# A change to a kernel

A Trainium2 kernel in raw Bass. Each change is traced through the code before it is run; then its result is given, and at the end why.

## The inputs

The reference program's inputs, by name, type and shape:

~~~text
x: float32 [4, 512, 512]
ctx_512: float32 [4, 512, 128]
L0_xattn_q_norm_w: float32 [512]
L0_xattn_k_norm_w: float32 [128]
L0_xattn_w_out: float32 [512, 512]
L0_ffn_W_router: float32 [512, 8]
L0_ffn_W_gate: float32 [512, 1376]
L0_ffn_W_up: float32 [512, 1376]
L0_ffn_W_down: float32 [1376, 512]
L0_ffn_sA_gate: float32 [512, 8]
L0_ffn_sB_gate: float32 [8, 1376]
L0_ffn_sA_up: float32 [512, 8]
L0_ffn_sB_up: float32 [8, 1376]
L0_ffn_sA_down: float32 [1376, 8]
L0_ffn_sB_down: float32 [8, 512]
L0_ffn_A_gate: float32 [8, 512, 8]
L0_ffn_B_gate: float32 [8, 8, 1376]
L0_ffn_A_up: float32 [8, 512, 8]
L0_ffn_B_up: float32 [8, 8, 1376]
L0_ffn_A_down: float32 [8, 1376, 8]
L0_ffn_B_down: float32 [8, 8, 512]
L0_ffn_expert_bias: float32 [8]
L1_xattn_W_k: float32 [128, 128]
L1_xattn_b_k: float32 [128]
L1_xattn_ln_gamma: float32 [512]
L1_xattn_ln_beta: float32 [512]
L1_ffn_router_w: float32 [64, 512]
L1_ffn_w_gate: float32 [64, 512, 192]
L1_ffn_w_up: float32 [64, 512, 192]
L1_ffn_w_down: float32 [64, 192, 512]
~~~

## The kernel

This version passes the check below. Parts that the changes do not touch are left out, as marked.

~~~python
import concourse.bass as bass
from concourse import mybir
F32 = mybir.dt.float32
F32R = mybir.dt.float32r
BF16 = mybir.dt.bfloat16
U32 = mybir.dt.uint32
ALU = mybir.AluOpType
ACT = mybir.ActivationFunctionType
AX = mybir.AxisListType.X
P = 128
B, T, C = 4, 512, 512
NT = T // P
KC = C // P
H, G = 16, 4
HPG = H // G
HD = C // H
CKV = G * HD
ROT = HD // 2
# ... lines 19 to 21 left out
NF = -(-DFF // P)
PJ = E0 + 2 * LR
# ... lines 24 to 26 left out
WCOLS = WAD + LR
E1, K1, F1, CAP = 64, 8, 192, 128
FH = F1 // 2
NTOK = B * T
ROWS = NTOK + P
HROW = C + E1
EPS_LN, EPS_RMS, EPS_SIM = 1e-5, 1e-5, 1e-6
class Chain:
    def __init__(self, engine, sem, per, base=0):
        self.engine, self.sem, self.per, self.base, self.n = engine, sem, per, base, 0
    def __call__(self, instruction):
        self.n += 1
        instruction.then_inc(self.sem, 1)
        self.engine.wait_ge(self.sem, self.base + self.n)
    def end(self):
        assert self.n == self.per, (self.sem, self.n, self.per)
def build(nc, x, ctx_in, w, out, hx):
    place = {"at": 16896}
    def sb(name, shape, dt=F32):
        size = 1
        for s in shape[1:]:
            size *= s
        size = -(-size * mybir.dt.size(dt) // 32) * 32
        t = nc.alloc_sbuf_tensor_at(name, shape, dt, offset=place["at"])
        place["at"] += size
        assert place["at"] <= 229344, (name, place["at"])
        return t
# ... lines 54 to 56 left out
    def bank(i, a=0, b=512, parts=P):
        return PS[0:parts, i * 512 + a:i * 512 + b]
    ident = sb("ident", [P, P])
    identb = sb("identb", [P, P], BF16)
    mask_qk = sb("mask_qk", [P, P], BF16)
    mask_kq = sb("mask_kq", [P, P], BF16)
# ... lines 63 to 69 stand in the diff
    mhalf = sb("mhalf", [P, 8])
    IDX = sb("IDX", [P, E1], U32)
    part3_base = place["at"]
    blockmask = sb("blockmask", [P, NT, P])
    sel = sb("sel", [P, HPG, P], F32R)
    cosw = sb("cosw", [P, NT, C])
    sinw = sb("sinw", [P, NT, C])
    cosk = sb("cosk", [P, NT, CKV])
    sink = sb("sink", [P, NT, CKV])
    woH = sb("woH", [P, KC, C], F32R)
    woL = sb("woL", [P, KC, C], F32R)
    acH = sb("acH", [P, KC, PJ], F32R)
    acL = sb("acL", [P, KC, PJ], F32R)
    bdH = sb("bdH", [LR, C], F32R)
    bdL = sb("bdL", [LR, C], F32R)
    wk = sb("wk", [CKV, CKV])
    bk_col = sb("bk_col", [P, 1])
    bk_row = sb("bk_row", [P, CKV])
# ... lines 88 to 90 left out
    rw = sb("rw", [P, KC, E1])
    X = sb("X", [P, NT, C])
    XIN = sb("XIN", [P, NT, C])
    CTX = sb("CTX", [P, NT, CKV])
    KVT = sb("KVT", [P, T])
    KV = sb("KV", [P, NT, CKV])
# ... lines 97 to 111 stand in the diff
    QST = [sb(f"QST{n}", [P, T], F32R) for n in range(HPG)]
    NM = sb("NM", [P, NT * HPG])
    NM2 = sb("NM2", [P, P])
# ... lines 115 to 118 left out
    RDB = sb("RDB", [P, NT * HPG, HD])
    PT = sb("PT", [P, 10, P * HPG])
    OT = sb("OT", [P, G, T])
    pt_at = [0, 4, 7, 9]
# ... lines 123 to 130 stand in the diff
    WRAW = [sb(f"WRAW{s}", [P, WCOLS]) for s in range(2)]
    WHI = [sb(f"WHI{s}", [P, WCOLS], F32R) for s in range(2)]
    WLO = [sb(f"WLO{s}", [P, WCOLS], F32R) for s in range(2)]
# ... lines 134 to 137 left out
    PA = sb("PA", [P, NT, PJ])
    LG = sb("LG", [P, NT, 2, LR])
# ... lines 140 to 160 left out
    wq_bc = sb("wq_bc", [P, C])
    wkn_bc = sb("wkn_bc", [P, CKV])
    cq = sb("cq", [P, NT, HD])
    sq = sb("sq", [P, NT, HD])
    ck = sb("ck", [P, NT, HD])
    sk = sb("sk", [P, NT, HD])
    wo_raw = sb("wo_raw", [P, KC, C])
    ac_raw = sb("ac_raw", [P, KC, PJ])
    bd_raw = sb("bd_raw", [LR, C])
    sel_raw = sb("sel_raw", [P, HPG, P])
    ZR = sb("ZR", [P, HROW])
    def cols(g, width, at=0, n=None):
        n = width if n is None else n
        return slice(g * width + at, g * width + at + n) if isinstance(g, int) else bass.ds(g * width + at, n)
    def row(g):
        return slice(g, g + 1) if isinstance(g, int) else bass.ds(g, 1)
    def rows(ap, n):
# ... lines 178 to 185 stand in the diff
             "xn_ready xT_ps xT_hi xT_lo pj_ps pa_ready sig_ready lg_ready lx_ps lx_hi lx_lo "
             "wg_hi wg_lo wd_hi wd_lo gate_ps up_ps sil_ready hid_ready hh_ready hl_ready dn_ps ha_ps "
             "ld_ready ld_ps ld_hi ld_lo ffn_ps x2_ready "
             "xn3_ready xT3_ps xT3_sb o1_ps o1_sb sim_ps y_ready e_ready x3_ready "
             "xn4_ready xT4_ps xT4_sb lgt_ps lgt_max lgt_exp mk_ready mk_ps key_ready "
             "hx_stored out_stored dve_step pool_step g_dve g_pool list_dve").split()
    S = {n: sem(n) for n in names}
    w_loaded = [sem("w_loaded0"), sem("w_loaded1")]
# ... lines 194 to 197 left out
    n_loads = [0]
    with nc.Block() as block:
        @block.sync
# ... lines 201 to 207 stand in the diff
            for dst, src in loads:
                n = len(src.shape)
                sp.dma_start(dst[(slice(None),) * n], src).then_inc(setup_loaded, 16)
            sp.dma_start(bk_col[:, :], w["bk"].rearrange("(p a) -> p a", a=1)).then_inc(setup_loaded, 16)
            for dst, src, n in ((bk_row, w["bk"], CKV), (gam, w["gamma"], T), (bet, w["beta"], T),
                                (ebias, w["ebias"], E0), (wq_bc, w["wq"], C), (wkn_bc, w["wkn"], CKV)):
                sp.dma_start(dst[:, :], bcast(src, n)).then_inc(setup_loaded, 16)
            n_loads[0] = len(loads) + 7
            sp.wait_ge(setup_dve, 3)
            sp.dma_start(hx[NTOK:ROWS, :], ZR[:, :]).then_inc(dummy_rows, 16)
            sp.dma_start(out[NTOK:ROWS, :], ZR[:, 0:C]).then_inc(dummy_rows, 16)
            sp.wait_ge(dummy_rows, 32)
        @block.vector
        def _(dve):
            step = Chain(dve, setup_dve, None)
            step(dve.memset(ZR[:, :], 0.0))
            step(dve.memset(zrow[:, :], 0.0))
            step(dve.memset(mhalf[:, :], -0.5))
            step(dve.memset(V8[:, :, :], 0.0))
            for n in range(HPG):
                c0 = n * P + (n * HD + P // 2) % P
# ... lines 229 to 257 left out
        def _(act):
            act.wait_ge(setup_loaded, 16 * n_loads[0])
            for dst, src in ((woH, wo_raw), (acH, ac_raw), (sel, sel_raw)):
                act.activation(dst[:, :, :], src[:, :, :], ACT.Copy).then_inc(setup_act, 1)
            act.activation(bdH[:, :], bd_raw[:, :], ACT.Copy).then_inc(setup_act, 1)
    DVE_B, POOL_B, ACT_B, DVE_G, POOL_G = KSTEPS["dve"], KSTEPS["pool"], KSTEPS["act"], KSTEPS["g_dve"], KSTEPS["g_pool"]
    def batch_start(engine, b):
        for name in ("end_sp", "end_pool", "end_act", "end_dve", "end_pe"):
            engine.wait_ge(S[name], 1 + b)
    def alone(engine, name):
        engine.sem_inc(S["alone_" + name], 1)
    def list_round(dve, n, c):
        step = Chain(dve, S["list_dve"], 6, n * 6)
        for h in range(2):
            src, dst = KEYS[h], KEYS[1 - h]
            alone(dve, "dve")
            step(dve.max(next8[:, :], src[:, :]))
            alone(dve, "dve")
            step(dve.match_replace(dst[:, :], next8[:, :], src[:, :], -1.0))
            step(dve.tensor_copy(LST[:, bass.ds(16 * c + 8 * h, 8)], next8[:, :]))
        step.end()
    MAX_UNITS = [(3, 0, 2, 0, 512), (3, 2, 2, 1024, 512), (2, 0, 2, 0, 512), (2, 2, 2, 1024, 512),
                 (1, 0, 4, 0, 256), (0, 0, 4, 1024, 128)]
    PROB_UNITS = [(0, n, 1) for n in range(HPG)] + [(1, n, 1) for n in range(HPG)] + [(2, 0, 2), (2, 2, 2), (3, 0, 4)]
    MU, PU = len(MAX_UNITS), len(PROB_UNITS)
# ... lines 283 to 294 stand in the diff
                    sp.wait_ge(S["wd_hi"], 1 + b * NF + f - 1)
# ... lines 296 to 303 stand in the diff
                load_w(NF - 1, 0)
                sp.wait_ge(S["key_ready"], 1 + b + 1)
                alone(sp, "sp")
                sp.dma_start(rows(hx[bass.ds(b * T, T), :], NT), HN[:, :, :]).then_inc(S["hx_stored"], 16)
                sp.dma_start(rows(out[bass.ds(b * T, T), :], NT), X[:, :, :]).then_inc(S["out_stored"], 16)
                sp.wait_ge(S["hx_stored"], 16 * (b + 1))
                sp.wait_ge(S["out_stored"], 16 * (b + 1))
                sp.sem_inc(S["end_sp"], 1)
# ... lines 312 to 330 stand in the diff
                    pool.wait_ge(S["stack_T"], 1 + 5 * gi)
                    kin = KR[:, :, cols(g, HD)].unsqueeze(2).broadcast_to([P, NT, 2, HD])
                    ks = KS[:, :, :].rearrange("p t (r s d) -> p t r s d", r=2, s=2)
                    alone(pool, "pool")
                    gstep(pool.tensor_copy(ks[:, :, :, 0, :].bitcast(F32R), kin))
                    alone(pool, "pool")
                    pool.tensor_tensor(ks[:, :, :, 1, :], kin, ks[:, :, :, 0, :], ALU.subtract).then_inc(S["stack_ready"], 1)
                    for n in range(HPG):
                        qin = QR[:, :, cols(g, P, n * HD, HD)].unsqueeze(2).broadcast_to([P, NT, 2, HD])
                        qs = QS[n][:, :, :].rearrange("p t (s r d) -> p t s r d", r=2, s=2)
                        gstep(pool.tensor_copy(qs[:, :, 0, :, :].bitcast(F32R), qin))
                        alone(pool, "pool")
                        pool.tensor_tensor(qs[:, :, 1, :, :], qin, qs[:, :, 0, :, :], ALU.subtract).then_inc(S["stack_ready"], 1)
                    gstep.end()
                def values(gi, g):
                    pool.wait_ge(S["pv_ps"], 1 + gi)
                    alone(pool, "pool")
                    diagonal = V8[:, :, :].rearrange("p t (n c) -> p t n c", c=P + HD)[:, :, :, 0:HD]
                    pool.tensor_copy(diagonal, CTX[:, :, cols(g, HD)].unsqueeze(2).broadcast_to(
                        [P, NT, HPG, HD])).then_inc(S["v_ready"], 1)
                def split_output(gi, g):
                    pool.wait_ge(S["o_ready"], 1 + gi + 1)
                    alone(pool, "pool")
                    pool.tensor_copy(OTH[:, row(g), :], OT[:, row(g), :]).then_inc(S["oT_hi"], 1)
                    pool.wait_ge(S["oT_hi"], 1 + gi + 1)
# ... lines 356 to 361 stand in the diff
                alone(pool, "pool")
                with pool.Fori(0, G - 2) as g:
                    stacks(b * G + g + 2, g + 2)
                    values(b * G + g + 1, g + 1)
                    split_output(b * G + g, g)
                values(b * G + G - 1, G - 1)
# ... lines 368 to 374 stand in the diff
                    hid_split(slot)
                def hid_split(slot):
                    alone(pool, "pool")
                    pool.tensor_copy(HH[slot][:, :], HID[:, :]).then_inc(S["hh_ready"], 1)
                def hidden_tail(f, slot):
                    pool.wait_ge(S["hh_ready"], 1 + b * NF + f + 1)
                    pool.tensor_tensor(HL[slot][:, :], HID[:, :], HH[slot][:, :], ALU.subtract).then_inc(S["hl_ready"], 1)
                pool.wait_ge(S["hid_ready"], 1 + b * NF + 1)
# ... lines 383 to 404 stand in the diff
                    for item, dst in ((0, KST), (1, QST[0]), (3, QST[2])):
                        act.wait_ge(S["stack_T"], 1 + 5 * gi + item + 1)
                        act.activation(dst[:, :], bank(item), ACT.Copy).then_inc(S["stack_sb_a"], 1)
                def probabilities(gi):
                    for u, (j, n0, nh) in enumerate(PROB_UNITS):
                        act.wait_ge(S["st_ps"], 1 + PU * gi + u + 1)
                        act.activation(PTj(j)[:, n0:n0 + nh, :], bank(4 + u % 2, 0, nh * (NT - j) * P).rearrange(
                            "p (n q) -> p n q", n=nh), ACT.Exp).then_inc(S["pt_ready"], 1)
                def unload(gi):
# ... lines 414 to 416 left out
                    act.activation(SUMS[hi, :], PS[hi, 6 * 512:7 * 512], ACT.Copy).then_inc(S["sums_sb"], 1)
                    act.activation(SUMS[lo, :], PS[lo, 7 * 512:8 * 512], ACT.Copy).then_inc(S["sums_sb"], 1)
                    act.wait_ge(S["o_ready"], 1 + gi)
                    act.activation(UN[lo, :], PS[lo, 6 * 512:7 * 512], ACT.Copy).then_inc(S["out_sb"], 1)
                    act.activation(UN[hi, :], PS[hi, 7 * 512:8 * 512], ACT.Copy).then_inc(S["out_sb"], 1)
                stacks(b * G)
                with act.Fori(0, G - 1) as g:
# ... lines 424 to 429 left out
                for t in range(NT):
                    act.wait_ge(S["xT_ps"], 1 + NT * b + t + 1)
                    act.activation(XTH[:, :, t * P:(t + 1) * P], bank(4 + t).rearrange("p (k q) -> p k q", k=KC),
                                   ACT.Copy).then_inc(S["xT_hi"], 1)
# ... lines 434 to 436 left out
                def wg_hi(f, slot, loads):
                    act.wait_ge(w_loaded[slot], 16 * loads)
                    act.activation(WHI[slot][:, 0:WD], WRAW[slot][:, 0:WD], ACT.Copy).then_inc(S["wg_hi"], 1)
                def wd_hi(slot):
                    act.activation(WHI[slot][:, WD:WCOLS], WRAW[slot][:, WD:WCOLS], ACT.Copy).then_inc(S["wd_hi"], 1)
# ... lines 442 to 454 left out
                for h in range(2):
                    act.wait_ge(S["lx_ps"], 1 + 2 * b + h + 1)
                    act.activation(LXH[:, h, :], bank(6 + h, parts=LR), ACT.Copy).then_inc(S["lx_hi"], 1)
# ... lines 458 to 464 left out
                act.activation(LDH[:, :], bank(3, parts=LR), ACT.Copy).then_inc(S["ld_hi"], 1)
                for t in range(NT):
                    act.wait_ge(S["xT3_ps"], 1 + NT * b + t + 1)
                    act.activation(XTF[:, :, t * P:(t + 1) * P], bank(t).rearrange("p (k q) -> p k q", k=KC),
                                   ACT.Copy).then_inc(S["xT3_sb"], 1)
                act.wait_ge(S["o1_ps"], 1 + b + 1)
                act.activation(OT1[:, :], bank(4), ACT.Copy, scale=float(C) ** -0.5).then_inc(S["o1_sb"], 1)
# ... lines 472 to 475 left out
                for t in range(NT):
                    act.wait_ge(S["xT4_ps"], 1 + NT * b + t + 1)
                    act.activation(XTF[:, :, t * P:(t + 1) * P], bank(4 + t).rearrange("p (k q) -> p k q", k=KC),
                                   ACT.Copy).then_inc(S["xT4_sb"], 1)
# ... lines 480 to 482 left out
                act.sem_inc(S["end_act"], 1)
        @block.vector
# ... lines 485 to 500 stand in the diff
                        alone(dve, "dve")
# ... lines 502 to 545 stand in the diff
                    "kv_dve", b + 1)
                step(dve.memset(NM2[:, :], 0.0))
                alone(dve, "dve")
                def maxima(gi):
                    for i, (item, bk, dst) in enumerate(((2, 2, QST[1]), (4, 5, QST[3]))):
                        dve.wait_ge(S["stack_T"], 1 + 5 * gi + item + 1)
                        sig(dve.tensor_copy(dst[:, :], bank(bk)), "stack_sb_d", 2 * gi + i + 1)
                    for i, (t, n0, nh, at, width) in enumerate(MAX_UNITS):
                        dve.wait_ge(S["s_ps"], 1 + MU * gi + i + 1)
                        src = PS[:, at:at + nh * width].rearrange("p (n k) -> p n k", n=nh)[:, :, 0:(t + 1) * P]
                        sig(dve.tensor_reduce(NM[:, t * HPG + n0:t * HPG + n0 + nh], src, AX, ALU.max, negate=True),
# ... lines 557 to 559 left out
                    sig(dve.tensor_tensor(NM2[:, 32:48], NM[:, :], NM2[:, 0:16], ALU.subtract), "nm_ready", gi + 1)
                    dve.wait_ge(S["mt_ps"], 1 + gi + 1)
                    sig(dve.tensor_tensor(RM[:, :].rearrange("p (t q) -> p t q", t=NT),
                                          bank(3, 0, P).unsqueeze(1).broadcast_to([P, NT, P]), blockmask[:, :, :],
                                          ALU.mult), "rm_ready", gi + 1)
# ... lines 565 to 592 left out
                    sig(dve.tensor_tensor(X[:, t, :], bank(2 + t), XIN[:, t, :], ALU.add), "x1_ready", NT * b + t + 1)
# ... lines 594 to 599 left out
                for i in range(2):
                    dve.wait_ge(S["pj_ps"], 1 + 2 * b + i + 1)
                    ins = dve.tensor_copy(PA[:, 2 * i:2 * i + 2, :],
# ... lines 603 to 633 left out
                for t in range(NT):
                    ins = dve.tensor_tensor(LG[:, t, :, :], PA[:, t, E0:PJ].rearrange("p (h r) -> p h r", h=2),
                                            WX[:, t, :].unsqueeze(1).broadcast_to([P, 2, LR]), ALU.mult)
                    if t < NT - 1:
                        step(ins)
                    else:
                        sig(ins, "lg_ready", b + 1)
                def w_rest(n, slot, a, z, hi, lo):
                    dve.wait_ge(S[hi], 1 + b * NF + n + 1)
                    sig(dve.tensor_tensor(WLO[slot][:, a:z], WRAW[slot][:, a:z], WHI[slot][:, a:z], ALU.subtract),
                        lo, b * NF + n + 1)
                def chunk(f, slot, last=False):
                    if not last:
# ... lines 647 to 651 left out
                    sig(dve.tensor_tensor(HID[:, :], SIL[:, :], bank(1), ALU.mult), "hid_ready", b * NF + f + 1)
                w_rest(0, 0, 0, WD, "wg_hi", "wg_lo")
                for h in range(2):
                    dve.wait_ge(S["lx_hi"], 1 + 2 * b + h + 1)
                    sig(dve.tensor_tensor(LXL[:, h, :], bank(6 + h, parts=LR), LXH[:, h, :], ALU.subtract),
# ... lines 657 to 668 stand in the diff
                                      WX[:, :, :], ALU.mult), "ld_ready", b + 1)
                dve.wait_ge(S["ld_hi"], 1 + b + 1)
                sig(dve.tensor_tensor(LDL[:, :], bank(3, parts=LR), LDH[:, :], ALU.subtract), "ld_lo", b + 1)
                for t in range(NT):
                    dve.wait_ge(S["ffn_ps"], 1 + NT * b + t + 1)
                    sig(dve.tensor_tensor(X[:, t, :], bank(4 + t), X[:, t, :], ALU.add), "x2_ready", NT * b + t + 1)
                layer_norm(X, XN, EPS_LN, "xn3_ready")
                for t in range(NT):
                    dve.wait_ge(S["sim_ps"], 1 + NT * b + t + 1)
# ... lines 678 to 684 stand in the diff
                                           ALU.subtract, ALU.mult))
                    step(dve.tensor_tensor(Y[:, t, :], Y[:, t, :], gam[:, :], ALU.mult))
                    step(dve.tensor_tensor(Y[:, t, :], Y[:, t, :], bet[:, :], ALU.add))
                    sig(dve.tensor_reduce(nmx[:, t:t + 1], Y[:, t, :], AX, ALU.max, negate=True),
                        "y_ready", NT * b + t + 1)
                for t in range(NT):
                    dve.wait_ge(S["e_ready"], 1 + NT * b + t + 1)
                    step(dve.reciprocal(sm[2][:, t:t + 1], ssum[:, t:t + 1]))
                    sig(dve.scalar_tensor_tensor(out=X[:, t, :], in0=Y[:, t, :], scalar=sm[2][:, t:t + 1],
                                                 in1=X[:, t, :], op0=ALU.mult, op1=ALU.add),
                        "x3_ready", NT * b + t + 1)
                layer_norm(X, HN, EPS_LN, "xn4_ready")
                dve.wait_ge(S["lgt_ps"], 1 + b + 1)
                lg = bank(0, 0, NT * E1).rearrange("p (t e) -> p t e", t=NT)
                step(dve.tensor_reduce(sm[2][:, :], lg, AX, ALU.max))
                sig(dve.tensor_tensor(SC[:, :, :], lg, sm[2][:, :].unsqueeze(2).broadcast_to([P, NT, E1]),
                                      ALU.subtract), "lgt_max", b + 1)
                dve.wait_ge(S["lgt_exp"], 1 + b + 1)
                step(dve.tensor_reduce(sm[2][:, :], SC[:, :, :], AX, ALU.add))
                step(dve.reciprocal(sm[3][:, :], sm[2][:, :]))
                step(dve.tensor_tensor(SC[:, :, :], SC[:, :, :], sm[3][:, :].unsqueeze(2).broadcast_to([P, NT, E1]),
                                       ALU.mult))
                for t in range(NT):
                    alone(dve, "dve")
                    step(dve.max(t8[:, t, :], SC[:, t, :]))
                    alone(dve, "dve")
                    step(dve.match_replace(SR[:, t, :], t8[:, t, :], SC[:, t, :], -1.0))
                sig(dve.tensor_scalar(MK[:, :, :], SR[:, :, :], 0.0, None, ALU.is_lt), "mk_ready", b + 1)
                step(dve.tensor_tensor(SR[:, :, :], MK[:, :, :], SC[:, :, :], ALU.mult))
                step(dve.tensor_reduce(sm[2][:, :], SR[:, :, :], AX, ALU.add))
                step(dve.tensor_scalar(sm[3][:, :], sm[2][:, :], 1e-20, None, ALU.add))
# ... lines 716 to 723 stand in the diff
        @block.tensor
        def _(pe):
            def three(dst, a, b_, first, last, **kw):
                pe.matmul(dst, a[0], b_[0], start=first, stop=False, **kw)
                pe.matmul(dst, a[0], b_[1], start=False, stop=False, **kw)
                return pe.matmul(dst, a[1], b_[0], start=False, stop=last, **kw)
            with pe.Fori(0, B) as b:
                batch_start(pe, b)
                pe.wait_ge(S["ctx_loaded"], 16 * (b + 1))
                for t in range(NT):
# ... lines 734 to 740 stand in the diff
                                   start=True, stop=True)
                mm.then_inc(S["kv_ps"], 1)
                pe.wait_ge(S["kv_act"], 1 + b + 1)
                pe.wait_ge(S["kv_dve"], 1 + b + 1)
# ... lines 745 to 751 left out
                def max_unit(gi, i):
                    t, n0, nh, at, width = MAX_UNITS[i]
# ... lines 754 to 756 left out
                    for n in range(nh):
# ... lines 758 to 763 left out
                def prob_unit(gi, u, parts="scores maxima"):
                    j, n0, nh = PROB_UNITS[u]
# ... lines 766 to 780 left out
                def times_v(gi, *units):
                    for u in units:
                        j, n0, nh = PROB_UNITS[u]
                        if u == 0:
                            pe.wait_ge(S["v_ready"], 1 + gi + 1)
# ... lines 786 to 984 left out
                pe.sem_inc(S["end_pe"], 1)
# ... lines 986 to 1013 left out
    with nc.Block() as block:
        @block.sync
        def _(sp):
# ... lines 1017 to 1023 left out
            with sp.Fori(1, E1 // NW) as i:
                for s in range(NW):
                    sp.wait_ge(M["y_ps"], 1 + i * NW + s + 1 - NW)
                    alone(sp, "sp")
                    sp.wait_ge(w1_loaded[s], 16 * i)
                    sp.wait_ge(w2_loaded[s], 16 * i)
# ... lines 1030 to 1032 left out
        def _(pool):
            def gather(e, s):
                alone(pool, "pool")
                pool.tensor_copy(IDX1[s][:, :], IDX[:, bass.ds(e, 1)]).then_inc(M["idx"], 1)
# ... lines 1037 to 1065 left out
            pool.wait_ge(scattered, 16 * E1)
        @block.tensor
        def _(pe):
            def rows_T(e, s, r):
                pe.wait_ge(gathered[s], 16 * (r + 1))
                pe.wait_ge(M["xgt_sb"], 1 + e - 1 if not isinstance(e, int) or e > 1 else 1)
# ... lines 1072 to 1074 left out
            def gate_up(e, s, r):
                pe.wait_ge(w1_loaded[s], 16 * (r + 1))
                pe.wait_ge(M["xgt_sb"], 1 + e + 1)
                pe.wait_ge(M["hm"], 1 + e - 1 if not isinstance(e, int) or e > 1 else 1)
# ... lines 1079 to 1097 left out
            pe.transpose(bank(0, 0, E1), LST[:, :], ident[0:E1, 0:E1]).then_inc(lst_ps, 1)
# ... lines 1099 to 1102 left out
            def expert(e, s, r):
                last = isinstance(e, int) and e == E1 - 1
# ... lines 1105 to 1113 left out
        def _(act):
            def rows_T(e, u):
                act.wait_ge(M["xgt_ps"], 1 + e + 1)
                act.wait_ge(M["gu_ps"], 1 + e - 1 if not isinstance(e, int) or e > 1 else 1)
                act.activation(XGT[u][:, :, :], bank(u).rearrange("p (k q) -> p k q", k=KC),
                               ACT.Copy).then_inc(M["xgt_sb"], 1)
            def silu(e, u):
                act.wait_ge(M["gu_ps"], 1 + e + 1)
                act.wait_ge(M["hm"], 1 + e - 1 if not isinstance(e, int) or e > 1 else 1)
                act.activation(SL[u][:, :], bank(2 + u, 0, F1), ACT.Silu).then_inc(M["sil"], 1)
            def down(e, s):
# ... lines 1125 to 1127 left out
                act.activation(YE[s % 4][:, :], bank(6 + s % 2), ACT.Copy).then_inc(M["y_sb"], 1)
# ... lines 1129 to 1141 left out
        def _(dve):
            dve.tensor_copy(KEYS[0][:, 0:CAP], LST[:, :]).then_inc(lst_ready, 1)
# ... lines 1144 to 1148 left out
            dve.wait_ge(S["list_dve"], 6 * (done + CAP // 16))
# ... lines 1150 to 1158 left out
            dve.tensor_scalar(IDX[:, :], LT[:, :], dummy[:, 0:1], None, ALU.add).then_inc(idx_ready, 1)
            def gated(e, s, r):
                u = s % 2
                dve.wait_ge(M["hm"], 1 + e - 1 if not isinstance(e, int) or e > 1 else 1)
                dve.tensor_copy(WC[u][:, :], XG[s][:, bass.ds(C + e, 1)]).then_inc(M["wc"], 1)
                dve.wait_ge(M["wc"], 1 + e + 1)
                dve.wait_ge(M["sil"], 1 + e + 1)
                dve.scalar_tensor_tensor(out=HM[u][:, :], in0=SL[u][:, :], scalar=WC[u][:, 0:1],
                                         in1=bank(2 + u, F1, 2 * F1), op0=ALU.mult,
                                         op1=ALU.mult).then_inc(M["hm"], 1)
            def hidden_T(e, u):
                dve.wait_ge(M["hmt_ps"], 1 + e + 1)
                dve.wait_ge(M["y_ps"], 1 + e - 1 if not isinstance(e, int) or e > 1 else 1)
                dve.tensor_copy(HMT[u][:, :, :], bank(4 + u, 0, 2 * P, parts=FH).rearrange(
# ... lines 1173 to 1175 left out
            def expert(e, s, r):
                hidden_T(e - 1, (s - 1) % 2)
                dve.wait_ge(gathered[s], 16 * (r + 1))
# ... lines 1179 to 1186 stand in the diff
    c = {}
    c["ident"] = np.eye(P, dtype=np.float32)
    bf = mybir.dt.np(BF16)
    c["identb"] = np.eye(P).astype(bf)
    later = p[None, :] > p[:, None]
    c["mask_qk"] = np.where(later, -1e30, 0.0).astype(bf)
    c["mask_kq"] = np.where(later.T, -1e30, 0.0).astype(bf)
    c["iota8"] = np.tile(np.arange(E0, dtype=np.float32), (P, 1))
    c["dummy"] = (NTOK + p).astype(np.float32)[:, None]
    c["revt"] = np.tile(2 * NTOK - np.arange(NTOK, dtype=np.float32), (E1, 1))
    r = p % 32
    live = (r < NT * HPG) & (p < 64)
    c["blockmask"] = ((r[:, None] // HPG == np.arange(NT)) & live[:, None]).astype(np.float32)[:, :, None] * np.ones(
        (1, 1, P), np.float32)
    c["sel"] = ((r[:, None] % HPG == np.arange(HPG)) & live[:, None]).astype(np.float32)[:, :, None] * np.ones(
        (1, 1, P), np.float32)
    inv = (np.float32(1.0) / np.float32(10000.0) ** (np.arange(0, HD, 2, dtype=np.float32) / np.float32(HD)))
    fr = np.outer(np.arange(T, dtype=np.float32), inv.astype(np.float32)).astype(np.float32)
    emb = np.concatenate([fr, fr], -1)
    cos, sin = np.cos(emb.astype(np.float64)), np.sin(emb.astype(np.float64))
# ... lines 1207 to 1211 left out
def lay_out(i):
# ... lines 1213 to 1221 left out
    o["bdown"] = np.ascontiguousarray(rowsb(a["L0_ffn_sB_down"], a["L0_ffn_B_down"]))
    st = np.zeros((NF, P, WCOLS), np.float32)
    bg, bu = rowsb(a["L0_ffn_sB_gate"], a["L0_ffn_B_gate"]), rowsb(a["L0_ffn_sB_up"], a["L0_ffn_B_up"])
    ad = np.concatenate([a["L0_ffn_sA_down"], ex(a["L0_ffn_A_down"])], 1)
    for f in range(NF):
# ... lines 1227 to 1231 left out
        st[f, 0:n, WD:WD + C] = a["L0_ffn_W_down"][f0:f1]
# ... lines 1233 to 1235 left out
    o["ffn"] = st.reshape(NF * P, WCOLS)
    o["wk"] = np.ascontiguousarray(a["L1_xattn_W_k"].T)
    o["rw"] = kp(a["L1_ffn_router_w"].T)
    o["bk"], o["gamma"], o["beta"] = a["L1_xattn_b_k"], a["L1_xattn_ln_gamma"], a["L1_xattn_ln_beta"]
    o["ebias"], o["wq"], o["wkn"] = a["L0_ffn_expert_bias"], a["L0_xattn_q_norm_w"], a["L0_xattn_k_norm_w"]
    gu = np.concatenate([a["L1_ffn_w_gate"], a["L1_ffn_w_up"]], 2)
# ... lines 1242 to 1249 stand in the diff
    import concourse.bacc as bacc
    from concourse.bass_utils import run_bass_kernel_spmd as run
    nc = bacc.Bacc("TRN2", target_bir_lowering=False, num_devices=1)
    arrays = {"in_" + k: np.ascontiguousarray(v) for k, v in {**lay_out(inputs), **shape_constants()}.items()}
    ap = {k[3:]: nc.dram_tensor(k, v.shape, mybir.dt.from_np(v.dtype), kind="ExternalInput").ap()
          for k, v in arrays.items()}
    out = nc.dram_tensor("out", (ROWS, C), F32, kind="ExternalOutput").ap()
    hx = nc.dram_tensor("hx", (ROWS, HROW), F32, kind="Internal").ap()
    build(nc, ap["x"], ap["ctx"], ap, out, hx)
    r = run(nc, [arrays], core_ids=[0])
    return r.results[0]["out"][0:NTOK].reshape(B, T, C)
~~~

## The check

Each version is built for the chip and then run in the instruction-level simulator with its race detector on. The run must end, and the outputs must be finite and agree with the reference within bounds. A version can fail by a data race, a semaphore race, a deadlock, NaN or inf, wrong values, a read of memory that it has not written, or a refusal by the build. The simulator fills memory that was never written with NaN and refuses most reads of bytes that still belong to an earlier tile. The race detector takes semaphore waits and drains, with what follows from them, as order. Queue order serves between TensorE's matmuls and transposes, except in the row-tile case below; on another engine it does not order a compute instruction's write after an earlier compute instruction's read, whatever the distance. It also counts as data races, when nothing orders them, two engines on one PSUM bank and 32-partition quadrant, reads included; two matmuls from different row tiles of one tiling mode into one bank and quadrant; and two Pool instructions in which different Q7 cores both read or both write the same 16 partitions, the cores being counted from each operand's start partition. A wait on an engine's compute instruction covers its earlier compute instructions. Most reads of SBUF or PSUM bytes last written under another tensor's name are refused, padding included.

## Change 1, to the kernel above

~~~diff
--- before.py
+++ after.py
@@ -63,7 +63,7 @@
     zrow = sb("zrow", [1, 512], BF16)
     iota8 = sb("iota8", [P, E0])
     dummy = sb("dummy", [P, 1])
-    revt = sb("revt", [E1, NTOK])
+    revt = sb("revt", [E1, T])
     KEYS = [sb(f"KEYS{i}", [E1, CAP + T]) for i in range(2)]
     LST = sb("LST", [E1, CAP])
     next8 = sb("next8", [E1, 8])
@@ -97,15 +97,18 @@
     V8 = sb("V8", [P, NT, HPG * (P + HD)])
     ST6 = sb("ST6", [P, NT, 6])
     MV = sb("MV", [P, NT, 2])
-    CST6 = sb("CST6", [P, NT, 6])
-    CMV = sb("CMV", [P, NT, 2])
     sm = [sb(f"sm{i}", [P, NT]) for i in range(6)]
     XN = sb("XN", [P, NT, C])
+    QR = sb("QR", [P, NT, C])
+    KR = sb("KR", [P, NT, CKV])
+    FST6 = sb("FST6", [P, 2 * NT, 6])
+    FMV = sb("FMV", [P, 2 * NT, 2])
+    fvar, finv = sb("fvar", [P, 2 * NT]), sb("finv", [P, 2 * NT])
+    fvar2, fscale, fms = sb("fvar2", [P, NT]), sb("fscale", [P, NT]), sb("fms", [P, NT])
+    XW, QA, QB = XN[:, 0, :], XN[:, 1, :], XN[:, 2, :]
     region = place["at"]
     OTH = sb("OTH", [P, KC, T], F32R)
     OTL = sb("OTL", [P, KC, T], F32R)
-    QR = sb("QR", [P, NT, C])
-    KR = sb("KR", [P, NT, CKV])
     KS = sb("KS", [P, NT, P])
     QS = [sb(f"QS{n}", [P, NT, P]) for n in range(HPG)]
     KST = sb("KST", [P, T], F32R)
@@ -123,8 +126,6 @@
     def PTj(j):
         return PT[:, pt_at[j]:pt_at[j] + NT - j, :].rearrange("p a b -> p (a b)").rearrange(
             "p (n q) -> p n q", n=HPG)
-    QA = PT[:, 0:4, :]
-    QB = PT[:, 4:8, :]
     place["at"] = region
     XTH = sb("XTH", [P, KC, T], F32R)
     XTL = sb("XTL", [P, KC, T], F32R)
@@ -178,8 +179,8 @@
         return ap.rearrange("(t p) c -> p t c", p=P)
     def bcast(ap, n):
         return ap.rearrange("(a n) -> a n", a=1).broadcast_to([P, n])
-    names = ("x_loaded ctx_loaded end_sp end_pool end_act end_dve end_pe alone_dve alone_pool alone_pe alone_sp "
-             "qab_ready q_ready k_pre norm_in norm_out ctxT_ps ctxT_sb kv_ps kv_act kv_dve "
+    names = ("x_loaded ctx_loaded rev_loaded f_in f_out f_dve end_sp end_pool end_act end_dve end_pe alone_dve alone_pool alone_pe alone_sp "
+             "qab_ready q_ready k_ready norm_in norm_out ctxT_ps ctxT_sb kv_ps kv_act kv_dve "
              "stack_ready stack_T stack_sb_a stack_sb_d v_ready s_ps s_max nm_ready mt_ps rm_ready "
              "st_ps pt_ready pv_ps sums_sb out_sb sums_T sums_inv inv_ps o_ready "
              "oT_ps oT_hi oT_lo op_ps x1_ready "
@@ -201,7 +202,7 @@
         def _(sp):
             loads = [(ident, w["ident"]), (identb, w["identb"]), (mask_qk, w["mask_qk"]),
                      (mask_kq, w["mask_kq"]), (iota8, w["iota8"]), (dummy, w["dummy"]),
-                     (revt, w["revt"]), (blockmask, w["blockmask"]), (sel_raw, w["sel"]),
+                     (blockmask, w["blockmask"]), (sel_raw, w["sel"]),
                      (cq, w["cos_q"]), (sq, w["sin_q"]), (ck, w["cos_k"]), (sk, w["sin_k"]),
                      (wo_raw, w["wo"]), (ac_raw, w["acat"]), (bd_raw, w["bdown"]),
                      (wk, w["wk"]), (rw, w["rw"])]
@@ -283,12 +284,25 @@
     with nc.Block() as block:
         @block.sync
         def _(sp):
+            def load_batch(b):
+                ctx_rows, x_rows = ((ap[b * T:(b + 1) * T, :] if isinstance(b, int) else ap[bass.ds(b * T, T), :])
+                                    for ap in (ctx_in, x))
+                sp.dma_start(CTX[:, :, :], rows(ctx_rows, NT)).then_inc(S["ctx_loaded"], 16)
+                sp.dma_start(XIN[:, :, :], rows(x_rows, NT)).then_inc(S["x_loaded"], 16)
+            load_batch(0)
             with sp.Fori(0, B) as b:
                 batch_start(sp, b)
                 alone(sp, "sp")
-                sp.dma_start(CTX[:, :, :], rows(ctx_in[bass.ds(b * T, T), :], NT)).then_inc(S["ctx_loaded"], 16)
-                sp.dma_start(XIN[:, :, :], rows(x[bass.ds(b * T, T), :], NT)).then_inc(S["x_loaded"], 16)
+                sp.wait_ge(S["v_ready"], 1 + G * (b + 1))
+                alone(sp, "sp")
+                sp.wait_ge(S["kv_ps"], 1 + b + 1)
+                alone(sp, "sp")
                 sp.wait_ge(S["x1_ready"], 1 + NT * (b + 1))
+                alone(sp, "sp")
+                sp.dma_start(WRAW[0][:, :], w["ffn"][0:P, :]).then_inc(w_loaded[0], 16)
+                sp.dma_start(WRAW[1][:, :], w["ffn"][P:2 * P, :]).then_inc(w_loaded[1], 16)
+                load_batch(b + 1)
+                sp.dma_start(revt[:, :], w["revt"][:, bass.ds(b * T, T)]).then_inc(S["rev_loaded"], 16)
                 def load_w(f, slot):
                     sp.wait_ge(S["wg_hi"], 1 + b * NF + f - 1)
                     sp.wait_ge(S["wg_lo"], 1 + b * NF + f - 1)
@@ -296,8 +310,6 @@
                     sp.wait_ge(S["wd_lo"], 1 + b * NF + f - 1)
                     alone(sp, "sp")
                     sp.dma_start(WRAW[slot][:, :], w["ffn"][bass.ds(f * P, P), :]).then_inc(w_loaded[slot], 16)
-                sp.dma_start(WRAW[0][:, :], w["ffn"][0:P, :]).then_inc(w_loaded[0], 16)
-                sp.dma_start(WRAW[1][:, :], w["ffn"][P:2 * P, :]).then_inc(w_loaded[1], 16)
                 with sp.Fori(1, NF // 2) as i:
                     load_w(2 * i, 0)
                     load_w(2 * i + 1, 1)
@@ -312,19 +324,28 @@
         @block.gpsimd
         def _(pool):
             step = Chain(pool, S["pool_step"], POOL_B)
+            def front_power(fb, n):
+                pool.wait_ge(S["f_in"], 1 + 2 * fb + n)
+                if n == 1:
+                    ins = pool.tensor_tensor(finv[:, :], fvar[:, :], mhalf[:, :], ALU.pow)
+                else:
+                    ins = pool.tensor_tensor(fms[:, :], fvar2[:, :], mhalf[:, 0:NT], ALU.pow)
+                ins.then_inc(S["f_out"], 1)
+            def front_q(fb, t):
+                pool.wait_ge(S["qab_ready"], 1 + NT * fb + t + 1)
+                if not isinstance(t, int):
+                    alone(pool, "pool")
+                pool.tensor_tensor(QR[:, row(t), :], QA.unsqueeze(1), QB.unsqueeze(1), ALU.add).then_inc(S["q_ready"], 1)
+            front_power(0, 1)
+            front_power(0, 2)
+            for t in range(NT):
+                front_q(0, t)
             with pool.Fori(0, B) as b:
                 step.base, step.n = b * POOL_B, 0
                 batch_start(pool, b)
-                def power(i, n):
-                    pool.wait_ge(S["norm_in"], 1 + 7 * b + n)
+                def power(n):
+                    pool.wait_ge(S["norm_in"], 1 + 4 * b + n)
                     pool.tensor_tensor(sm[1][:, :], sm[0][:, :], mhalf[:, 0:NT], ALU.pow).then_inc(S["norm_out"], 1)
-                for n in range(1, 4):
-                    power(0, n)
-                for t in range(NT):
-                    pool.wait_ge(S["qab_ready"], 1 + NT * b + t + 1)
-                    pool.tensor_tensor(QR[:, t, :], QA[:, t, :], QB[:, t, :], ALU.add).then_inc(S["q_ready"], 1)
-                pool.wait_ge(S["q_ready"], 1 + NT * (b + 1))
-                pool.wait_ge(S["k_pre"], 1 + b + 1)
                 gstep = Chain(pool, S["g_pool"], POOL_G)
                 def stacks(gi, g):
                     gstep.base, gstep.n = gi * POOL_G, 0
@@ -356,6 +377,8 @@
                     alone(pool, "pool")
                     pool.tensor_tensor(OTL[:, row(g), :], OT[:, row(g), :], OTH[:, row(g), :],
                                        ALU.subtract).then_inc(S["oT_lo"], 1)
+                pool.wait_ge(S["q_ready"], 1 + NT * (b + 1))
+                pool.wait_ge(S["k_ready"], 1 + b + 1)
                 stacks(b * G, 0)
                 values(b * G, 0)
                 stacks(b * G + 1, 1)
@@ -368,7 +391,7 @@
                 split_output(b * G + G - 2, G - 2)
                 split_output(b * G + G - 1, G - 1)
                 pool.wait_ge(S["oT_lo"], 1 + G * (b + 1))
-                power(0, 4)
+                power(1)
                 def hidden(f, slot):
                     pool.wait_ge(S["hid_ready"], 1 + b * NF + f + 1)
                     pool.wait_ge(S["dn_ps"], 1 + b * NF + f - 1)
@@ -383,22 +406,29 @@
                 pool.wait_ge(S["dn_ps"], 1 + b * NF)
                 hid_split(0)
                 hidden_tail(0, 0)
+                front_power(b + 1, 1)
+                front_power(b + 1, 2)
                 alone(pool, "pool")
-                with pool.Fori(0, NF // 2) as i:
+                with pool.Fori(0, NF // 2 - 1) as i:
                     for d in (1, 2):
                         hidden(2 * i + d, d % 2)
                         hidden_tail(2 * i + d, d % 2)
-                power(0, 5)
-                power(0, 6)
-                power(0, 7)
-                pool.wait_ge(S["norm_out"], 1 + 7 * (b + 1))
+                        if d == 1:
+                            front_q(b + 1, i)
+                for f in (NF - 2, NF - 1):
+                    hidden(f, f % 2)
+                    hidden_tail(f, f % 2)
+                power(2)
+                power(3)
+                power(4)
+                pool.wait_ge(S["norm_out"], 1 + 4 * (b + 1))
                 pool.sem_inc(S["end_pool"], 1)
         @block.scalar
         def _(act):
             with act.Fori(0, B) as b:
                 batch_start(act, b)
                 act.wait_ge(S["ctxT_ps"], 1 + b + 1)
-                act.activation(XN[:, 0, :], bank(0), ACT.Copy).then_inc(S["ctxT_sb"], 1)
+                act.activation(XN[:, 3, :], bank(0), ACT.Copy).then_inc(S["ctxT_sb"], 1)
                 act.wait_ge(S["kv_ps"], 1 + b + 1)
                 act.activation(KVT[:, :], bank(1), ACT.Identity, bias=bk_col[:, 0:1]).then_inc(S["kv_act"], 1)
                 def stacks(gi):
@@ -485,16 +515,75 @@
         def _(dve):
             step = Chain(dve, S["dve_step"], DVE_B)
             gstep = Chain(dve, S["g_dve"], DVE_G)
+            fstep = Chain(dve, S["f_dve"], KSTEPS["f_dve"])
+            def sig(instruction, name, value):
+                instruction.then_inc(S[name], 1)
+                dve.wait_ge(S[name], 1 + value)
+            def front_norms(fb):
+                fstep.base, fstep.n = fb * KSTEPS["f_dve"], 0
+                dve.wait_ge(S["ctx_loaded"], 16 * (fb + 1))
+                dve.wait_ge(S["x_loaded"], 16 * (fb + 1))
+                alone(dve, "dve")
+                for i in range(2 * NT):
+                    ins = dve.bn_stats(FST6[:, i, :], CTX[:, i, :] if i < NT else XIN[:, i - NT, :])
+                    if i < 2 * NT - 1:
+                        ins.then_inc(S["f_dve"], 1)
+                        fstep.n += 1
+                    else:
+                        fstep(ins)
+                for i in range(2 * NT):
+                    alone(dve, "dve")
+                    ins = dve.bn_aggr(FMV[:, i, :], FST6[:, i, :])
+                    if i < 2 * NT - 1:
+                        ins.then_inc(S["f_dve"], 1)
+                        fstep.n += 1
+                    else:
+                        fstep(ins)
+                fstep(dve.tensor_tensor(fscale[:, :], FMV[:, 0:NT, 0], FMV[:, 0:NT, 0], ALU.mult))
+                fstep(dve.tensor_tensor(fscale[:, :], fscale[:, :], FMV[:, 0:NT, 1], ALU.add))
+                fstep(dve.tensor_scalar(fvar[:, 0:NT], fscale[:, :], EPS_RMS, None, ALU.add))
+                sig(dve.tensor_scalar(fvar[:, NT:2 * NT], FMV[:, NT:2 * NT, 1], EPS_LN, None, ALU.add),
+                    "f_in", 2 * fb + 1)
+                dve.wait_ge(S["f_out"], 1 + 2 * fb + 1)
+                fstep(dve.tensor_tensor(fscale[:, :], finv[:, NT:2 * NT], finv[:, NT:2 * NT], ALU.mult))
+                fstep(dve.tensor_tensor(fscale[:, :], fscale[:, :], FMV[:, NT:2 * NT, 1], ALU.mult))
+                sig(dve.tensor_scalar(fvar2[:, :], fscale[:, :], EPS_RMS, None, ALU.add), "f_in", 2 * fb + 2)
+                dve.wait_ge(S["f_out"], 1 + 2 * fb + 2)
+                fstep(dve.tensor_tensor(fscale[:, :], finv[:, NT:2 * NT], fms[:, :], ALU.mult))
+            def rotary(xm, qa, qb, tab_c, tab_s, last):
+                hv = lambda ap, a, z: ap.rearrange("p (h d) -> p h d", d=HD)[:, :, a:z]
+                fstep(dve.tensor_tensor(qa, xm, tab_c, ALU.mult))
+                fstep(dve.tensor_tensor(hv(qb, 0, ROT), hv(xm, ROT, HD), hv(tab_s, 0, ROT), ALU.mult))
+                last(dve.tensor_tensor(hv(qb, ROT, HD), hv(xm, 0, ROT), hv(tab_s, ROT, HD), ALU.mult))
+            def front_q(fb, t):
+                if isinstance(t, int):
+                    xt, sc, mn, tc, ts = XIN[:, t, :], fscale[:, t:t + 1], FMV[:, NT + t, 0:1], cosw[:, t, :], sinw[:, t, :]
+                else:
+                    xt, sc, mn = (XIN[:, bass.ds(t, 1), :].rearrange("p t c -> p (t c)"), fscale[:, bass.ds(t, 1)],
+                                  FMV[:, bass.ds(NT + t, 1), 0])
+                    tc, ts = (tab[:, bass.ds(t, 1), :].rearrange("p t c -> p (t c)") for tab in (cosw, sinw))
+                dve.wait_ge(S["q_ready"], 1 + NT * fb + t)
+                fstep(dve.tensor_scalar(XW, xt, mn, sc, ALU.subtract, ALU.mult))
+                rotary(XW, QA, QB, tc, ts, lambda ins: sig(ins, "qab_ready", NT * fb + t + 1))
+            def front_k(fb):
+                dve.wait_ge(S["q_ready"], 1 + NT * (fb + 1))
+                flat = lambda ap: ap.rearrange("p t c -> p (t c)")
+                fstep(dve.tensor_tensor(XW.rearrange("p (t c) -> p t c", t=NT), CTX[:, :, :],
+                                        finv[:, 0:NT].unsqueeze(2).broadcast_to([P, NT, CKV]), ALU.mult))
+                rotary(XW, QA, QB, flat(cosk[:, :, :]), flat(sink[:, :, :]), fstep)
+                sig(dve.tensor_tensor(flat(KR[:, :, :]), QA, QB, ALU.add), "k_ready", fb + 1)
+            front_norms(0)
+            for t in range(NT):
+                front_q(0, t)
+            front_k(0)
+            fstep.end()
             with dve.Fori(0, B) as b:
                 step.base, step.n = b * DVE_B, 0
                 batch_start(dve, b)
-                def sig(instruction, name, value):
-                    instruction.then_inc(S[name], 1)
-                    dve.wait_ge(S[name], 1 + value)
                 norms = [0]
                 def inverse_root():
                     norms[0] += 1
-                    dve.wait_ge(S["norm_out"], 1 + 7 * b + norms[0])
+                    dve.wait_ge(S["norm_out"], 1 + 4 * b + norms[0])
                 def stats(src, s6, mv):
                     for t in range(NT):
                         step(dve.bn_stats(s6[:, t, :], src[:, t, :]))
@@ -502,44 +591,11 @@
                         step(dve.bn_aggr(mv[:, t, :], s6[:, t, :]))
                 def layer_norm(src, dst, eps, ready):
                     stats(src, ST6, MV)
-                    sig(dve.tensor_scalar(sm[0][:, :], MV[:, :, 1], eps, None, ALU.add), "norm_in", 7 * b + norms[0] + 1)
+                    sig(dve.tensor_scalar(sm[0][:, :], MV[:, :, 1], eps, None, ALU.add), "norm_in", 4 * b + norms[0] + 1)
                     inverse_root()
                     for t in range(NT):
                         sig(dve.tensor_scalar(dst[:, t, 0:C], src[:, t, :], MV[:, t, 0:1], sm[1][:, t:t + 1],
                                               ALU.subtract, ALU.mult), ready, NT * b + t + 1)
-                dve.wait_ge(S["ctx_loaded"], 16 * (b + 1))
-                stats(CTX, CST6, CMV)
-                step(dve.tensor_tensor(sm[2][:, :], CMV[:, :, 0], CMV[:, :, 0], ALU.mult))
-                step(dve.tensor_tensor(sm[2][:, :], sm[2][:, :], CMV[:, :, 1], ALU.add))
-                sig(dve.tensor_scalar(sm[0][:, :], sm[2][:, :], EPS_RMS, None, ALU.add), "norm_in", 7 * b + 1)
-                inverse_root()
-                step(dve.tensor_copy(sm[4][:, :], sm[1][:, :]))
-                dve.wait_ge(S["x_loaded"], 16 * (b + 1))
-                stats(XIN, ST6, MV)
-                sig(dve.tensor_scalar(sm[0][:, :], MV[:, :, 1], EPS_LN, None, ALU.add), "norm_in", 7 * b + 2)
-                inverse_root()
-                step(dve.tensor_copy(sm[2][:, :], sm[1][:, :]))
-                step(dve.tensor_tensor(sm[3][:, :], sm[2][:, :], sm[2][:, :], ALU.mult))
-                step(dve.tensor_tensor(sm[3][:, :], sm[3][:, :], MV[:, :, 1], ALU.mult))
-                sig(dve.tensor_scalar(sm[0][:, :], sm[3][:, :], EPS_RMS, None, ALU.add), "norm_in", 7 * b + 3)
-                inverse_root()
-                step(dve.tensor_tensor(sm[3][:, :], sm[2][:, :], sm[1][:, :], ALU.mult))
-                def rotary(xm, qa, qb, tab_c, tab_s, nh, last):
-                    hv = lambda ap, a, z: ap.rearrange("p (h d) -> p h d", h=nh)[:, :, a:z]
-                    step(dve.tensor_tensor(qa, xm, tab_c, ALU.mult))
-                    step(dve.tensor_tensor(hv(qb, 0, ROT), hv(xm, ROT, HD), hv(tab_s, 0, ROT), ALU.mult))
-                    last(dve.tensor_tensor(hv(qb, ROT, HD), hv(xm, 0, ROT), hv(tab_s, ROT, HD), ALU.mult))
-                dve.wait_ge(S["kv_ps"], 1 + b + 1)
-                for t in range(NT):
-                    step(dve.tensor_scalar(XN[:, t, :], XIN[:, t, :], MV[:, t, 0:1], sm[3][:, t:t + 1],
-                                           ALU.subtract, ALU.mult))
-                    rotary(XN[:, t, :], QA[:, t, :], QB[:, t, :], cosw[:, t, :], sinw[:, t, :], H,
-                           lambda ins: sig(ins, "qab_ready", NT * b + t + 1))
-                dve.wait_ge(S["q_ready"], 1 + NT * (b + 1))
-                for t in range(NT):
-                    step(dve.tensor_scalar(XN[:, t, 0:CKV], CTX[:, t, :], sm[4][:, t:t + 1], None, ALU.mult))
-                    rotary(XN[:, t, 0:CKV], QA[:, t, 0:CKV], QB[:, t, 0:CKV], cosk[:, t, :], sink[:, t, :], G, step)
-                sig(dve.tensor_tensor(KR[:, :, :], QA[:, :, 0:CKV], QB[:, :, 0:CKV], ALU.add), "k_pre", b + 1)
                 dve.wait_ge(S["kv_ps"], 1 + b + 1)
                 sig(dve.tensor_tensor(KV[:, :, :], bank(2).rearrange("p (t d) -> p t d", t=NT),
                                       bk_row[:, :].unsqueeze(1).broadcast_to([P, NT, CKV]), ALU.add),
@@ -657,12 +713,20 @@
                         "lx_lo", 2 * b + h + 1)
                 step(dve.tensor_copy(KEYS[0][:, 0:CAP], LST[:, :]))
                 chunk(0, 0)
+                front_norms(b + 1)
+                fdone = fstep.n
                 alone(dve, "dve")
                 with dve.Fori(0, NF // 2 - 1) as i:
                     for d in (1, 2):
                         chunk(2 * i + d, d % 2)
                         list_round(dve, (NF // 2 - 1) * 2 * b + 2 * i + d - 1, 2 * i + d - 1)
+                        if d == 1:
+                            fstep.base, fstep.n = (b + 1) * KSTEPS["f_dve"] + fdone + i * 3, 0
+                            front_q(b + 1, i)
                 chunk(NF - 2, 1)
+                fstep.base, fstep.n = (b + 1) * KSTEPS["f_dve"], fdone + 3 * NT
+                front_k(b + 1)
+                fstep.end()
                 chunk(NF - 1, 0, last=True)
                 dve.wait_ge(S["ha_ps"], 1 + b + 1)
                 sig(dve.tensor_tensor(LG[:, :, 0, :], bank(2, 0, NT * LR).rearrange("p (t r) -> p t r", t=NT),
@@ -678,7 +742,7 @@
                     step(dve.bn_stats(ST6[:, t, :], bank(t)))
                     alone(dve, "dve")
                     step(dve.bn_aggr(MV[:, t, :], ST6[:, t, :]))
-                sig(dve.tensor_scalar(sm[0][:, :], MV[:, :, 1], EPS_SIM, None, ALU.add), "norm_in", 7 * b + norms[0] + 1)
+                sig(dve.tensor_scalar(sm[0][:, :], MV[:, :, 1], EPS_SIM, None, ALU.add), "norm_in", 4 * b + norms[0] + 1)
                 inverse_root()
                 for t in range(NT):
                     step(dve.tensor_scalar(Y[:, t, :], bank(t), MV[:, t, 0:1], sm[1][:, t:t + 1],
@@ -716,8 +780,9 @@
                 step(dve.reciprocal(sm[2][:, :], sm[3][:, :]))
                 step(dve.tensor_tensor(HN[:, :, C:HROW], SR[:, :, :],
                                        sm[2][:, :].unsqueeze(2).broadcast_to([P, NT, E1]), ALU.mult))
+                dve.wait_ge(S["rev_loaded"], 16 * (b + 1))
                 dve.wait_ge(S["mk_ps"], 1 + b + 1)
-                sig(dve.tensor_tensor(KEYS[0][:, CAP:CAP + T], bank(1, parts=E1), revt[:, bass.ds(b * T, T)],
+                sig(dve.tensor_tensor(KEYS[0][:, CAP:CAP + T], bank(1, parts=E1), revt[:, :],
                                       ALU.mult), "key_ready", b + 1)
                 dve.sem_inc(S["end_dve"], 1)
             step.end()
@@ -734,7 +799,7 @@
                     mm = pe.transpose(bank(0, t * P, (t + 1) * P), CTX[:, t, :], ident[:, :])
                 mm.then_inc(S["ctxT_ps"], 1)
                 pe.wait_ge(S["ctxT_sb"], 1 + b + 1)
-                ctxT = XN[:, 0, :]
+                ctxT = XN[:, 3, :]
                 pe.matmul(bank(1), wk[:, :], ctxT, start=True, stop=True)
                 for t in range(NT):
                     mm = pe.matmul(bank(2, t * P, (t + 1) * P), ctxT[:, t * P:(t + 1) * P], wk[:, :],
@@ -1179,8 +1244,8 @@
                 gated(e, s, r)
             experts(dve, expert, 1, E1)
             hidden_T(E1 - 1, 1)
-BY_DMA = {"x_loaded", "ctx_loaded", "hx_stored", "out_stored", "dve_step", "g_dve", "g_pool", "list_dve"}
-KSTEPS = {"dve": 153, "pool": 0, "act": 0, "g_dve": 3, "g_pool": 5}
+BY_DMA = {"x_loaded", "ctx_loaded", "hx_stored", "out_stored", "dve_step", "g_dve", "g_pool", "list_dve", "f_dve", "rev_loaded"}
+KSTEPS = {"f_dve": 38, "dve": 102, "pool": 0, "act": 0, "g_dve": 3, "g_pool": 5}
 def shape_constants():
     import numpy as np
     p = np.arange(P)
@@ -1242,8 +1307,8 @@
     o["w1"] = np.ascontiguousarray(gu.reshape(E1, KC, P, 2 * F1).transpose(0, 2, 1, 3)).reshape(E1 * P, -1)
     o["w2"] = np.ascontiguousarray(a["L1_ffn_w_down"].reshape(E1, 2, FH, C).transpose(0, 2, 1, 3)).reshape(
         E1 * FH, -1)
-    o["x"] = a["x"].reshape(NTOK, C)
-    o["ctx"] = a["ctx_512"].reshape(NTOK, CKV)
+    o["x"] = np.concatenate([a["x"].reshape(NTOK, C), np.zeros((T, C), np.float32)], 0)
+    o["ctx"] = np.concatenate([a["ctx_512"].reshape(NTOK, CKV), np.zeros((T, CKV), np.float32)], 0)
     return o
 def kernel(**inputs):
     import numpy as np
~~~

### Trace

Step 1. Hunks in order.
- `revt` shrinks to [E1, T].
- CST6 and CMV go. QR and KR move before `region`. FST6, FMV, fvar, finv, fvar2, fscale, fms are new. XW, QA, QB become XN[:,0], XN[:,1], XN[:,2].
- The QA/QB views of PT go.
- Semaphores rev_loaded, f_in, f_out, f_dve are added; k_ready replaces k_pre.
- revt leaves the setup loads.
- SP: CTX/XIN load 0 precedes the loop; load b+1, WRAW and revt follow x1_ready.
- Pool: front_power and front_q run before the loop and inside the FFN; `power` counts 4 per batch; the hidden loop loses one trip.
- ACT and PE: ctxT uses XN[:,3].
- DVE: front_norms, front_q, front_k; key product reads the small revt.
- KSTEPS and BY_DMA change; x and ctx get T zero rows.

Step 2. Space. The persistent part changes by -6144 (revt), -128 (CST6, CMV), +10240 (QR, KR) and +416 (FST6 192, FMV 64, five small tensors at 32), so +4384 bytes. The attention region itself loses 10240, net -5856. The FFN layout grows by 4384, but its widths (LR, WCOLS, lines 140-160) are left out, so no total can be formed.

Step 3. What is NF? `load_w(NF - 1, 0)` after pairs 2i, 2i+1 makes NF-1 even. list_round fills LST's 128 columns in 16s with (NF//2 - 1)*2 rounds, so NF//2 - 1 = 4 and NF = 11. DVE runs chunks 0, 1..8, 9, 10. Pool runs hidden 0, then 1..8, then (9, 10), with slots 1 and 0. front_q(b+1, i) gets i = 0..3 = NT tiles. The counts match.

Step 4. Step counts. Removed from `step`: 8+2+1+8+3+1 = 23, Q tiles 4*3 = 12, K tiles 4*4 = 16; 51 in all, and 153-51 = 102. fstep: 16 stats/aggr, 3, 2, 1 = 22; Q 12; K 4; total 38. In the loop, the base is (b+1)*38 + 22 + 3i with n = 0..3; front_k resumes at 34 and ends at 38. `fstep.end()` holds both times. norm_in occurs at xn, xn3, sim, xn4: four, matching `4 * b + n`.

Step 5. Are the semaphore starts right? f_dve and rev_loaded are in BY_DMA and waited without the 1; f_in, f_out and k_ready are waited with it. The initialising lines are left out, but the pattern agrees with dve_step and norm_in. Setup's n_loads follows len(loads), plus bk_col and six broadcasts.

Step 6. SP reloads CTX for b+1. Readers: PE transposes, before kv_ps; pool `values`, four v_ready per batch, waited at 1+4(b+1); DVE front_norms(b) and front_k(b), before x1_ready. XIN's last printed reader is the x1 add, waited at 1+4(b+1). ctx_loaded: batch b's PE wait of 16(b+1) is passed before kv_ps lets SP issue the next load, and front_norms(b+1) waits 16(b+2) before another can be issued. No later increment can fill an earlier wait, which is the Trainium skill's DMA page's concern about two in-flight transfers sharing a semaphore.

Step 7. Last trip, b = 3: load_batch(4) reads rows 2048..2559, and the arrays now have 2560. Zero input gives variances 0 + 1e-5, whose -0.5 power is finite; sel for the dummy batch is never consumed. DVE waits for both loads at 80, so none is outstanding when part 3 reuses memory.

Step 8. revt: DMA in batch b against DVE's read in b-1. SP passed key_ready and end_dve of b-1. DVE waits rev_loaded 16(b+1) before reading. Columns b*T onward now sit at column 0, so the values agree.

Step 9. XN sharing. Batch b's layer_norm writes XN[:,0:3]; pool's last QA/QB read is covered since front_k waits q_ready 1+4(b+1), and DVE's own reads by k_ready. XN[:,3] is read by the kv matmuls; DVE waits kv_ps before. During batch 0, ACT writes tile 3 while DVE writes tiles 0..2: disjoint. Could front_q(b+1) overwrite XN before PE has transposed it? xT_hi waits xT_ps, and lx_hi, waited by DVE before chunk 0, follows lx_ps from PE; a wait on PE covers its earlier transposes. After front_k, layer_norm to xn3 rewrites XN, with all pool reads finished.

Step 10. Within front_q: XW is written under fstep, QA and the first half of QB under fstep, the other half under qab_ready. Tile t+1 waits q_ready 1+4fb+t+1 only at the next call, which is exactly pool's read of tile t. XW's readers ended at qab_ready. QR write against pool's own reads in stacks: the later `pool.wait_ge(S["oT_hi"], ...)` covers earlier pool instructions. KR, written by DVE, follows q_ready of b+1, which covers pool's stacks. Attention b+1 waits q_ready and k_ready before stacks.

Step 11. Statistics. The first seven bn_stats are unwaited but write disjoint rows, and the eighth's wait covers them. finv and fms: pool rewrites after f_in, which DVE posts after its front_k(b) wait. fvar rewriting follows f_out. finv[:,0:4] remains for K; fscale is inv * (inv²·var + eps)^-0.5, as before. `d=HD` over the flat 512 gives 16 head groups, for K as four tiles of four heads, so tables line up.

Step 12. Deadlock? DVE front_norms(b+1) stands after chunk 0 and needs loads issued at x1_ready, then f_out. Pool reaches front_power after hidden_tail(0), which needs hid_ready of chunk 0. Pool's front_q(i) needs DVE after chunk 2i+1; that chunk needs pool only through hidden 2i. Last, front_k waits q_ready of i = 3, issued by pool after hidden_tail(7), before 8. No cycle on the printed lines; PE's FFN loop is left out.

Step 13. Moved region. Attention buffers now lie under other FFN buffers, but WRAW loads follow x1_ready, behind the output projection and pool's oT_lo. PT no longer receives QA/QB; PROB_UNITS write all ten blocks before use. Front code writes nothing inside the region.

Step 14. Operands. QA.unsqueeze(1) is [P,1,512], matching QR[:, row(t), :]. The run-time pointer scalars FMV[:, ds(NT+t,1), 0] and fscale[:, ds(t,1)] are [P,1] fp32 of one dtype, as the Trainium skill's VectorE page requires. All start at partition 0, so no quadrant mismatch arises.

Step 15. Weighing. No fault followed. The riskiest access is the front's reuse of XN[:,0:3] inside the FFN, closed by `dve.wait_ge(S["lx_hi"], ...)` before and by front_k's q_ready wait after. What remains is unseen: FFN space growth of 4384 bytes and run-time scalar operands. The forecast is a pass.

Verdict before the run: it passes the check (chance of passing: 80 in 100).

### Result

The version passed the check.

## Why change 1 passed

A near version failed with a data race:

~~~text
RaceCondition: Single-core race (core 0)
WRITE(XN_96) without proper synchronization with prior op READ(XN_96) which is PE instruction #5, but this WRITE is only synchronized with PE instructions through #0.
Prior Instruction I-2495 :  PE Matmult wait:S[ctxT_sb]>=R[PE_tmp_2492] out=[dt.float32@PS_set+512:[[4096, 128], [1, 512]]] in=[dt.float32@XN_96_set:[[2048, 128], [1, 512]], dt.float32@wk_75_set:[[128, 128], [1, 128]]] start_tensor_calc=True stop_tensor_calc=True tile_size=(128, 128) tile_position=(0, 0) 
[cut]
~~~

From that version to this one:

~~~diff
--- before.py
+++ after.py
@@ -293,6 +293,9 @@
             with sp.Fori(0, B) as b:
                 batch_start(sp, b)
+                alone(sp, "sp")
                 sp.wait_ge(S["v_ready"], 1 + G * (b + 1))
+                alone(sp, "sp")
                 sp.wait_ge(S["kv_ps"], 1 + b + 1)
+                alone(sp, "sp")
                 sp.wait_ge(S["x1_ready"], 1 + NT * (b + 1))
                 alone(sp, "sp")
@@ -426,5 +429,5 @@
                 batch_start(act, b)
                 act.wait_ge(S["ctxT_ps"], 1 + b + 1)
-                act.activation(XN[:, 0, :], bank(0), ACT.Copy).then_inc(S["ctxT_sb"], 1)
+                act.activation(XN[:, 3, :], bank(0), ACT.Copy).then_inc(S["ctxT_sb"], 1)
                 act.wait_ge(S["kv_ps"], 1 + b + 1)
                 act.activation(KVT[:, :], bank(1), ACT.Identity, bias=bk_col[:, 0:1]).then_inc(S["kv_act"], 1)
@@ -797,5 +800,5 @@
                 mm.then_inc(S["ctxT_ps"], 1)
                 pe.wait_ge(S["ctxT_sb"], 1 + b + 1)
-                ctxT = XN[:, 0, :]
+                ctxT = XN[:, 3, :]
                 pe.matmul(bank(1), wk[:, :], ctxT, start=True, stop=True)
                 for t in range(NT):
~~~

The easiest place to break was the context scratch in batch 0. DVE now runs `front_norms(0)`, `front_q(0, t)` and `front_k(0)` before its loop, so no `batch_start` and no kv_ps wait precedes its writes to XW, QA and QB, which are XN tiles 0, 1 and 2. Meanwhile ACT fills the context transpose and PE reads it.

The near version kept that transpose in `XN[:, 0, :]`. The message names PE #5, which counts as the first matmul after four transposes, reading XN at tile 0 with wk, and an XN write synchronised with PE only through #0. The message does not name the writer; it is likely DVE's XW write, since ACT's copy waits for ctxT_ps and so covers #4.

This version uses `act.activation(XN[:, 3, :], bank(0), ACT.Copy)` and `ctxT = XN[:, 3, :]`. The other lines that differ, three `alone(sp, "sp")` calls, only increment `alone_sp` between SP's waits and touch no XN access. The front never touches tile 3. DVE's later layer-norm write of that tile follows its in-loop `dve.wait_ge(S["kv_ps"], 1 + b + 1)`.

The kernel before the change could use tile 0 because DVE waited for kv_ps before its first XN write. The deciding rule, that a write needs a wait covering another engine's earlier read of the same bytes, comes from the check and the message.

The trace in hindsight. Step 9 decided it: "ACT writes tile 3 while DVE writes tiles 0..2: disjoint". That is the exact separation the near version lacked, although step 15 ranked the FFN-time reuse of XN as riskier.

One slip, in step 7: "sel for the dummy batch is never consumed". `sel` is a constant table loaded once; what no attention reads is QR and KR of batch 4. The byte sum (4384), the step counts (51 removed, 102 and 38) and NF = 11 recount correctly.

Steps 2, 5, 9 and 12 rested partly on left-out lines: FFN sizes, semaphore starts, the lx_ps chain and PE's FFN loop. The pass settles space, the build's acceptance of run-time scalars, and the absence of deadlock in the simulator. A chip run is not run.

To carry over. When work is hoisted ahead of a batch loop, list the waits it used to follow, and check in the first trip whether its scratch overlaps bytes that other engines are still reading.
